# Pre-norm graph attention, two graph convolutions, then windowed LSTM passes

A Trainium2 kernel in raw Bass, and a series of changes to it. Each change is traced through the code, then its result is given.

Five engine programs run in one block, ordered only by semaphores; `X_GROUPS` tiles the input with `QUARTER` equal to 16, so there are 64 tiles and `PAIRS` is 16. `ticks` software-pipelines `phase_a` (first layer norm and graph attention) over pairs of graphs on the scalar, vector and tensor engines: integer ticks first, then a `Fori` loop unrolled by three, then a tail. In the first four tail ticks each engine also runs `phase_b`, which does the second norm, the two graph convolutions and a one-step LSTM, and it then finishes `phase_b` alone. The Pool engine turns the statistics counted by `stats_ok` into scales and shifts and reports them on `ln_ok`. LSTM rounds for windows of 2, 3 and 4 steps follow on split high and low parts, and the result is added into `xs` and stored.

## The inputs

The reference program's inputs, by name, type and shape:

~~~text
x: float32 [32, 256, 128]
adj: float32 [256, 256]
L0_gnn_W: float32 [128, 128]
L0_gnn_a: float32 [256, 1]
L1_gnn_Wg0: float32 [128, 128]
L1_gnn_bg0: float32 [128]
L1_gnn_Wg1: float32 [128, 128]
L1_gnn_bg1: float32 [128]
L1_gnn_Wih: float32 [4, 512, 128]
L1_gnn_Whh: float32 [4, 512, 128]
L1_gnn_bih: float32 [4, 512]
L1_gnn_bhh: float32 [4, 512]
~~~

## The kernel

This version passes the check below. Parts that the changes do not touch are left out, as marked.

~~~python
import concourse.bass as bass
from concourse import mybir
from contextlib import ExitStack
def preln_gat_gcn_lstm_kernel(
    nc: bass.Bass,
    x: bass.AP,
    adj: bass.AP,
    adj_t: bass.AP,
    w_gat: bass.AP,
    w_gat_t: bass.AP,
    a_gat: bass.AP,
    w_gcn0: bass.AP,
    b_gcn0: bass.AP,
    w_gcn1: bass.AP,
    b_gcn1: bass.AP,
    w_ih_t: bass.AP,
    w_hh_t: bass.AP,
    b_ih_t: bass.AP,
    b_hh_t: bass.AP,
    out: bass.AP,
):
    fp32 = mybir.dt.float32
    fp32r = mybir.dt.float32r
    ALU = mybir.AluOpType
    ACT = mybir.ActivationFunctionType
    B, N, D = x.shape
    P = 128
    assert D == P and N == 2 * P
    TILES = B * N // P
    PAIRS = B // 2
    NODES = B * N
    QUARTER = TILES // 4
    X_GROUPS = [(0, 8), (8, 8)] + [(c * QUARTER, QUARTER) for c in range(1, 4)]
    PN = 2 * N
    EPS = 1e-5
    SLOPE = 0.2
    MASKED = -1e30
    SKIPS = 4
    GCN_LOADS = 10
    GATES = 4
    I, F, G, O = range(GATES)
# ... lines 42 to 44 left out
    with ctx:
        def sb(name, shape, dt=fp32):
            return ctx.enter_context(nc.sbuf_tensor(name, shape, dt))
        def sem(name):
            return ctx.enter_context(nc.semaphore(name))
# ... lines 50 to 92 left out
        with ExitStack() as early:
            def sb_early(name, shape):
                return early.enter_context(nc.sbuf_tensor(name, shape, fp32))
# ... lines 96 to 103 left out
        with ExitStack() as parts_end:
            h_lo = parts_end.enter_context(nc.sbuf_tensor("h_lo", [P, NODES], fp32r))
# ... lines 106 to 108 left out
        R_C, R_TC, R_IG, R_H = 4, 5, 6, 7
        def one_row(r):
            return lw[:, 1, r, :]
        ps = ctx.enter_context(nc.psum_tensor("ps", [P, 8, 512], fp32))
# ... lines 113 to 150 left out
        a_PT = sem("a_PT")
        a_pT = sem("a_pT")
        a_att = sem("a_att")
        a_x1 = sem("a_x1")
        b_v = sem("b_v")
        b_mm = [None] + [sem(f"b_mm{s}") for s in range(1, 5)]
        b_hi = [sem(f"b_hi{s}") for s in range(5)]
        b_lo = [sem(f"b_lo{s}") for s in range(5)]
# ... lines 159 to 161 left out
        one_h = sem("one_h")
        one_hi = sem("one_hi")
        one_lo = sem("one_lo")
        c_gate = [sem(f"c_gate{q}") for q in range(2)]
        c_act = [sem(f"c_act{q}") for q in range(2)]
        c_h = [sem(f"c_h{q}") for q in range(2)]
        c_ig = [sem(f"c_ig{q}") for q in range(2)]
        c_fc = [sem(f"c_fc{q}") for q in range(2)]
        c_cell = [sem(f"c_cell{q}") for q in range(2)]
        c_hi = [sem(f"c_hi{q}") for q in range(2)]
        c_lo = [sem(f"c_lo{q}") for q in range(2)]
        d_T = sem("d_T")
        d_out = sem("d_out")
        stored = sem("stored")
        BESIDE = 4
        def ticks(eng, depth, unroll, body, first=0, beside=None):
            def alive(t):
                return lambda s: 0 <= t - s < PAIRS
            lead = depth + 1 + (PAIRS - depth - 1) % unroll
            for t in range(first, lead):
                body(t, t, alive(t))
            with eng.Fori(0, (PAIRS - lead) // unroll) as it:
                for k in range(unroll):
                    body(it * unroll + (lead + k), lead + k, lambda s: True)
            for t in range(PAIRS, PAIRS + depth):
                body(t, t, alive(t))
                if beside and t - PAIRS < BESIDE:
                    beside(t - PAIRS, t - PAIRS, alive(t - PAIRS))
        def lstm_rounds(eng, its, body):
            body(0, True)
            with eng.Fori(1, its) as it:
                body(it, False)
        def after(eng, s, n, least):
            if isinstance(n, int):
                if n > least:
                    eng.wait_ge(s, n)
            else:
                eng.wait_ge(s, n)
        LSTM = [(2, 4), (3, 4), (4, 8)]
        def lstm_shape(p, nb):
            return N // p, nb * (N // p), B // (2 * nb)
        def gates_of(p):
            return GATES * p - 1
# ... lines 205 to 214 left out
        LAST = LSTM[-1][0]
        def parts_of(p):
            return p - 1 if p == LAST else p
        def count(it, per, base, back=0):
            return it * per + (base - back * per)
        def open_step(idx, it, first):
            if not first:
                return idx, it, 1
            return (idx - 1, lstm_shape(*LSTM[idx - 1])[2], 1) if idx > 0 else None
        def chunk_starts(eng, it, nb, back=0):
            starts = [count(it, 2 * nb * N, par * nb * N, back) for par in range(2)]
            return starts if isinstance(it, int) else [eng.snap(s) for s in starts]
        def window_cols(buf, p, nb, start, k):
            nw = N // p
            v = buf[:, bass.ds(start, nb * N)]
            if N % p == 0:
                return v.rearrange("f (w s) -> f w s", s=p)[:, :, k]
            v = v.rearrange("f (b t) -> f b t", b=nb)[:, :, k:k + (nw - 1) * p + 1:p]
            return v.rearrange("f b w -> f w b")
        def like_cols(buf2d, p, nb):
            nw, cols, _ = lstm_shape(p, nb)
            v = buf2d[:, 0:cols]
            if N % p == 0:
                return v
            return v.rearrange("f (w b) -> f w b", b=nb)
        block = ctx.enter_context(nc.Block())
        @block.sync
        def _(sp):
            for (lo, cnt), arrived in zip(X_GROUPS, x_in):
                sp.dma_start(xs[:, lo:lo + cnt, :], x_v[:, lo:lo + cnt, :]).then_inc(arrived, 16)
            sp.dma_start(wraw[:, 0], w_ih_t).then_inc(lstm_w_in, 16)
            sp.dma_start(wraw[:, 1], w_hh_t).then_inc(lstm_w_in, 16)
            with sp.Fori(0, PAIRS // 2) as q:
                sp.wait_ge(d_out, q * 2 + 1)
                sp.dma_start(out_v[:, bass.ds(q * 8, 4), :], xs[:, bass.ds(q * 8, 4), :]).then_inc(stored, 16)
            sp.wait_ge(stored, 16 * PAIRS)
        @block.gpsimd
        def _(pool):
            n = 0
            def done(ins):
                nonlocal n
                n += 1
                ins.then_inc(pool_step, 1)
                pool.wait_ge(pool_step, n)
# ... lines 259 to 265 left out
            done(nc.gpsimd.memset(half[:, :], -0.5))
            def norm_scale(which, lo, cnt):
                st = stats[:, which, lo:lo + cnt, :]
                me, qe, mo, qo = st[:, :, 1], st[:, :, 2], st[:, :, 4], st[:, :, 5]
# ... lines 270 to 279 left out
                done(nc.gpsimd.tensor_scalar(b, b, -0.5, 0.0, ALU.mult, ALU.add))
                nc.gpsimd.tensor_tensor(sh, b, sc, ALU.mult).then_inc(ln_ok, cnt // 4)
                pool.wait_ge(ln_ok, which * PAIRS + (lo + cnt) // 4)
            for lo, cnt in X_GROUPS:
                pool.wait_ge(stats_ok, lo + cnt)
                norm_scale(0, lo, cnt)
            pool.wait_ge(gcn_w_in, GCN_LOADS * 16)
# ... lines 287 to 304 left out
            for c in range(4):
                pool.wait_ge(stats_ok, TILES + (c + 1) * QUARTER)
                norm_scale(1, c * QUARTER, QUARTER)
        @block.scalar
        def _(act):
# ... lines 310 to 322 left out
            def normalise(which, q, which_tiles, s_v):
                for k in which_tiles:
                    i = q * 4 + k
                    ins = nc.scalar.activation(v_norm[:, k, :],
                                               xs[:, bass.ds(i, 1), :].rearrange("p o f -> p (o f)"), ACT.Relu,
                                               scale=scale[:, which, bass.ds(i, 1)],
                                               bias=shift[:, which, bass.ds(i, 1)])
                ins.then_inc(s_v, 1)
            def phase_a(t, ph, live):
                if live(1):
                    act.wait_ge(a_T, t)
                    after(act, a_W, t - 1, 0)
                    nc.scalar.activation(hT[:, :], psT, ACT.Relu).then_inc(a_hT, 1)
                if live(0):
                    if isinstance(t, int):
                        act.wait_ge(ln_ok, t + 1 if t < 6 else PAIRS)
                    after(act, a_T, t, 0)
                    normalise(0, t, (2, 3), a_ya)
                if live(2):
                    m = (ph - 2) % 3
                    act.wait_ge(a_bias, t - 1)
                    after(act, a_P, t - 2, 0)
                    for k in range(4):
                        nc.scalar.activation(e_low[:, k], score[:, m, k], ACT.Exp, scale=SLOPE,
                                             bias=ebias[:, m, k, 1:2])
                        ins = nc.scalar.activation(e_one[:, k], score[:, m, k], ACT.Exp,
                                                   bias=ebias[:, m, k, 0:1])
                    ins.then_inc(a_exp, 1)
                if live(1):
                    act.wait_ge(a_W, t)
                    after(act, a_att, t - 3, 0)
                    nc.scalar.activation(
                        wh[:, (ph - 1) % 3, :, 0:D + 1].rearrange("p (b u) f -> p b u f", b=2),
                        psW.rearrange("p b (u f) -> p b u f", u=2), ACT.Copy).then_inc(a_wh, 1)
                if live(3):
                    act.wait_ge(a_PT, t - 2)
                    after(act, a_att, t - 3, 0)
                    nc.scalar.activation(pT[:, :, :].rearrange("p k i -> p (k i)"),
                                         psPT.rearrange("p b n -> p (b n)"), ACT.Copy).then_inc(a_pT, 1)
            act.wait_ge(ones_ok, 1)
            def phase_b(t, ph, live):
                if live(6):
                    act.wait_ge(one_cell, t - 5)
                    nc.scalar.activation(one_row(R_TC), one_row(R_C), ACT.Tanh).then_inc(one_act, 1)
                if live(5):
                    for j, g in enumerate((I, G, O)):
                        act.wait_ge(one_gate, t * 3 + (j + 1 - 15))
                        if g == O:
                            after(act, one_h, t - 5, 0)
                        nc.scalar.activation(one_row(g), ps[:, 4 + g, :], ACT.Tanh if g == G else ACT.Sigmoid,
                                             bias=bl[:, g:g + 1]).then_inc(one_act, 1)
                for s in (4, 3, 2, 1):
                    if not live(s):
                        continue
                    act.wait_ge(b_mm[s], t - s + 1)
                    if s == 4:
                        dst = h_hi[:, bass.ds((t - 4) * PN, PN)]
                    else:
                        dst = s_hi[:, s, :]
                        after(act, b_mm[s + 1], t - s, 0)
                    nc.scalar.activation(dst, ps[:, s - 1, :], ACT.Copy if s in (1, 3) else ACT.Relu).then_inc(b_hi[s], 1)
                if live(0):
                    after(act, b_lo[0], t, 0)
                    if isinstance(t, int) and t == 0:
                        act.wait_ge(a_T, PAIRS)
                    act.wait_ge(ln_ok, t + (PAIRS + 1))
                    normalise(1, t, range(4), b_v)
            ticks(act, 4, 3, phase_a, beside=phase_b)
            ticks(act, 6, 1, phase_b, first=BESIDE)
            act.wait_ge(wl_ok, 2)
            def cell_tanh(idx, it, back, k, par):
                p, nb = LSTM[idx]
                cols = lstm_shape(p, nb)[1]
                act.wait_ge(c_cell[par], count(it, p, h_base[p] + k + 1, back))
                nc.scalar.activation(lw[:, par, R_TC, 0:cols], lw[:, par, R_C, 0:cols], ACT.Tanh
                                     ).then_inc(c_act[par], 1)
            for idx, (p, nb) in enumerate(LSTM):
                nw, cols, its = lstm_shape(p, nb)
                def one(it, first):
                    def gate(k, par, g):
                        j = ([I, G, O] if k == 0 else [I, G, F, O]).index(g)
                        before = 0 if k == 0 else 3 + 4 * (k - 1)
                        act.wait_ge(c_gate[par], count(it, gates_of(p), gate_base[p] + before + j + 1))
                        if k == 0 and g == O:
                            after(act, c_h[par], count(it, p, h_base[p]), 0)
                        nc.scalar.activation(lw[:, par, g, 0:cols], ps[:, 4 * par + g, 0:cols],
                                             ACT.Tanh if g == G else ACT.Sigmoid,
                                             bias=bl[:, (p - 1) * GATES + g:(p - 1) * GATES + g + 1]
                                             ).then_inc(c_act[par], 1)
                    for g in (I, G, O):
                        gate(0, 0, g)
                    if open_step(idx, it, first):
                        q_idx, q_it, back = open_step(idx, it, first)
                        cell_tanh(q_idx, q_it, back, LSTM[q_idx][0] - 1, 1)
                    cell_tanh(idx, it, 0, 0, 0)
                    if first and idx == 0:
                        act.wait_ge(one_h, PAIRS)
                    for g in (I, G, O):
                        gate(0, 1, g)
# ... lines 422 to 427 left out
                                cell_tanh(idx, it, 0, k, par)
                lstm_rounds(act, its, one)
            p, nb = LSTM[-1]
            cell_tanh(len(LSTM) - 1, lstm_shape(p, nb)[2], 1, p - 1, 1)
            with act.Fori(0, PAIRS // 2) as q:
                act.wait_ge(d_out, q * 2 + 2)
                act.dma_start(out_v[:, bass.ds(q * 8 + 4, 4), :], xs[:, bass.ds(q * 8 + 4, 4), :]).then_inc(stored, 16)
        @block.vector
        def _(dve):
            n = 0
            def done(ins):
                nonlocal n
                n += 1
                ins.then_inc(dve_step, 1)
                dve.wait_ge(dve_step, n)
            def first_statistics(c, part):
                dve.wait_ge(x_in[c], 16)
                for k in range(8):
                    i = X_GROUPS[c][0] + part * 8 + k
                    nc.vector.bn_stats(stats[:, 0, i, :], xs[:, i, :]).then_inc(stats_ok, 1)
            first_statistics(0, 0)
            first_statistics(1, 0)
            dve.wait_ge(wa_ps, 1)
            nc.vector.tensor_copy(wext[:, D:D + 1], ps[:, 0, 0:1])
            nc.vector.tensor_copy(wa2[:, :], ps[:, 0, 1:2].to_broadcast([P, P])).then_inc(wa_ok, 1)
            first_statistics(2, 0)
            dve.wait_ge(adj_in, 16)
            done(nc.vector.tensor_scalar(adj_neg[:, :, :], adj_raw[:, :, :], 0.0, MASKED, ALU.is_equal, ALU.mult))
            def adj_parts():
                dve.wait_ge(adjT_in, 16)
                done(nc.vector.tensor_copy(adjT_hi[:, :, :], adjT_raw[:, :, :]))
                nc.vector.tensor_tensor(adjT_lo[:, :, :], adjT_raw[:, :, :], adjT_hi[:, :, :].bitcast(fp32),
                                        ALU.subtract).then_inc(adjT_ok, 1)
            def row_sum_parts():
                dve.wait_ge(rs_ps, 1)
                nc.vector.tensor_copy(rs_full[:, :].bitcast(fp32r), ps[:, 7, 0:N]).then_inc(rs_full_ok, 1)
                dve.wait_ge(rs_full_ok, 1)
                nc.vector.tensor_copy(rs_parts[0:64], rs_full[0:64])
                nc.vector.tensor_tensor(rs_parts[64:96], ps[64:96, 7, 0:N], rs_full[64:96], ALU.subtract
                                        ).then_inc(rs_ok, 1)
            base = n + 1
            def phase_a(t, ph, live):
                def statistics(k):
                    if live(5):
                        if k == 0:
                            dve.wait_ge(a_x1, (t - 5) * 2 + 2)
                        i = (t - 5) * 4 + k
                        nc.vector.bn_stats(stats[:, 1, bass.ds(i, 1), :].rearrange("p o s -> p (o s)"),
                                           xs[:, bass.ds(i, 1), :].rearrange("p o f -> p (o f)")
                                           ).then_inc(stats_ok, 1)
                if live(2):
                    m = (ph - 2) % 3
                    a1 = wh[:, m, :, D]
                    dve.wait_ge(a_wh, t - 1)
                    dve.wait_ge(a_t, t - 1)
                    nc.vector.tensor_tensor(vtop[:, :], m2[:, m, :], a1, ALU.add).then_inc(dve_step, 1)
                    statistics(0)
                    dve.wait_ge(dve_step, (t - 2) * 3 + (base + 1))
                    nc.vector.tensor_scalar(vneg[:, :], vtop[:, :], -SLOPE, None, ALU.mult).then_inc(dve_step, 1)
                    statistics(1)
                    dve.wait_ge(dve_step, (t - 2) * 3 + (base + 2))
                    nc.vector.scalar_tensor_tensor(negm[:, :], vtop[:, :], -1.0, vneg[:, :], ALU.mult,
                                                   ALU.min).then_inc(dve_step, 1)
                    statistics(2)
                    dve.wait_ge(dve_step, (t - 2) * 3 + (base + 3))
                    nc.vector.tensor_tensor(ebias[:, m, :, 0], a1, negm[:, :], ALU.add)
                    nc.vector.scalar_tensor_tensor(ebias[:, m, :, 1], a1, SLOPE, negm[:, :], ALU.mult,
                                                   ALU.add).then_inc(a_bias, 1)
                    statistics(3)
                else:
                    for k in range(4):
                        statistics(k)
                if live(0):
                    after(dve, a_T, t, 0)
                    if isinstance(t, int):
                        dve.wait_ge(ln_ok, t + 1 if t < 6 else PAIRS)
                    for k in range(2):
                        i = t * 4 + k
                        ins = nc.vector.tensor_scalar(v_norm[:, k, :],
                                                      xs[:, bass.ds(i, 1), :].rearrange("p o f -> p (o f)"),
                                                      scale[:, 0, bass.ds(i, 1)], shift[:, 0, bass.ds(i, 1)],
                                                      ALU.mult, ALU.add)
                    ins.then_inc(a_yd, 1)
                if live(4):
# ... lines 512 to 516 left out
                    for k in range(4):
                        if k == 3 and live(1):
                            dve.wait_ge(a_S, t)
                        xt = xs[:, bass.ds((t - 4) * 4 + k, 1), :].rearrange("p o f -> p (o f)")
                        ins = nc.vector.scalar_tensor_tensor(xt, pa[:, k // 2, k % 2, 0:D], rinv[:, k:k + 1], xt,
                                                             ALU.mult, ALU.add)
# ... lines 523 to 525 left out
                        dve.wait_ge(a_S, t)
                    m = (ph - 1) % 3
                    for k in range(4):
                        b, u = k // 2, k % 2
                        ins = nc.vector.tensor_tensor_reduce(
                            out=score[:, m, k], in0=psS[:, b * N:(b + 1) * N], in1=adj_neg[:, u, :], scale=1.0,
                            scalar=-3e38, op0=ALU.add, op1=ALU.max, accum_out=m2[:, m, k:k + 1])
                    ins.then_inc(a_t, 1)
                if live(2):
                    dve.wait_ge(a_exp, t - 1)
                    after(dve, a_PT, t - 2, 0)
                    nc.vector.tensor_tensor(prob[:, :, :], e_one[:, :, :], e_low[:, :, :],
                                            ALU.max).then_inc(a_P, 1)
                if isinstance(t, int) and t == 1:
                    adj_parts()
                if isinstance(t, int) and t == 3:
                    row_sum_parts()
                if isinstance(t, int) and t < 5:
                    first_statistics((t + 5) // 2, (t + 1) % 2)
            def phase_b(t, ph, live):
                if live(6):
                    hi, lo = (h[:, bass.ds((t - 6) * PN, PN)] for h in (h_hi, h_lo))
                    dve.wait_ge(one_act, t * 4 - 20)
                    after(dve, one_lo, t - 6, 0)
                    nc.vector.tensor_tensor(one_row(R_H), one_row(O), one_row(R_TC), ALU.mult).then_inc(one_h, 1)
                    dve.wait_ge(one_h, t - 5)
                    nc.vector.tensor_copy(hi, one_row(R_H)).then_inc(one_hi, 1)
                if live(5):
                    dve.wait_ge(one_act, t * 4 - 18)
                    nc.vector.tensor_tensor(one_row(R_C), one_row(I), one_row(G), ALU.mult).then_inc(one_cell, 1)
                if live(6):
                    dve.wait_ge(one_hi, t - 5)
                    nc.vector.tensor_tensor(lo, one_row(R_H), hi.bitcast(fp32), ALU.subtract).then_inc(one_lo, 1)
                for s in (4, 3, 2, 1):
                    if not live(s):
                        continue
                    dve.wait_ge(b_hi[s], t - s + 1)
                    if s == 4:
                        hi = h_hi[:, bass.ds((t - 4) * PN, PN)]
                        dst = h_lo[:, bass.ds((t - 4) * PN, PN)]
                    else:
                        hi, dst = s_hi[:, s, :], s_lo[:, s, :]
                        after(dve, b_mm[s + 1], t - s, 0)
                    if s in (1, 3):
                        ins = nc.vector.tensor_tensor(dst, ps[:, s - 1, :], hi.bitcast(fp32), ALU.subtract)
                    else:
                        ins = nc.vector.scalar_tensor_tensor(dst, ps[:, s - 1, :], 0.0, hi.bitcast(fp32), ALU.max,
                                                             ALU.subtract)
                    ins.then_inc(b_lo[s], 1)
                if live(0):
                    v = v_norm[:, :, :].rearrange("p k f -> p (k f)")
                    dve.wait_ge(b_v, t + 1)
                    after(dve, b_mm[1], t, 0)
                    nc.vector.tensor_copy(s_hi[:, 0, :], v).then_inc(b_hi[0], 1)
                    dve.wait_ge(b_hi[0], t + 1)
                    nc.vector.tensor_tensor(s_lo[:, 0, :], v, s_hi[:, 0, :].bitcast(fp32),
                                            ALU.subtract).then_inc(b_lo[0], 1)
            ticks(dve, 5, 3, phase_a, beside=phase_b)
            ticks(dve, 6, 1, phase_b, first=BESIDE)
            def row(par, r, cols):
                return lw[:, par, r, 0:cols]
            def acts(idx, it, back, par, k, n_):
                p = LSTM[idx][0]
                before = 0 if k == 0 else 4 + 5 * (k - 1)
                dve.wait_ge(c_act[par], count(it, gates_of(p) + p, act_base[p] + before + n_, back))
            def places(idx, starts, par, k):
                p, nb = LSTM[idx]
                cols = lstm_shape(p, nb)[1]
                if k < p - 1:
                    return s_hi[:, par, 0:cols], s_lo[:, par, 0:cols], lambda v: v[:, 0:cols]
                return (window_cols(h_hi, p, nb, starts[par], k), window_cols(h_lo, p, nb, starts[par], k),
                        lambda v: like_cols(v, p, nb))
            def part_hi(idx, it, back, starts, k, par):
                hi, lo, shaped = places(idx, starts, par, k)
                acts(idx, it, back, par, k, 4 if k == 0 else 5)
                nc.vector.tensor_tensor(hi, shaped(lw[:, par, O, :]), shaped(lw[:, par, R_TC, :]), ALU.mult
                                        ).then_inc(c_hi[par], 1)
            def full_h(idx, it, back, k, par):
                cols = lstm_shape(*LSTM[idx])[1]
                nc.vector.tensor_tensor(row(par, R_H, cols), row(par, O, cols), row(par, R_TC, cols), ALU.mult
                                        ).then_inc(c_h[par], 1)
            def part_lo(idx, it, back, starts, k, par):
                p = LSTM[idx][0]
                hi, lo, shaped = places(idx, starts, par, k)
                dve.wait_ge(c_hi[par], count(it, parts_of(p), h_base[p] + k + 1, back))
                dve.wait_ge(c_h[par], count(it, p, h_base[p] + k + 1, back))
                nc.vector.tensor_tensor(lo, shaped(lw[:, par, R_H, :]), hi.bitcast(fp32), ALU.subtract
                                        ).then_inc(c_lo[par], 1)
            def result_h(idx, it, back, starts, par):
                p, nb = LSTM[idx]
                acts(idx, it, back, par, p - 1, 5)
                nc.vector.tensor_tensor(window_cols(h32, p, nb, starts[par], p - 1),
                                        lw[:, par, O, 0:lstm_shape(p, nb)[1]],
                                        lw[:, par, R_TC, 0:lstm_shape(p, nb)[1]], ALU.mult).then_inc(c_h[par], 1)
            def join(idx, starts, k, par):
                p, nb = LSTM[idx]
                hi, lo = (window_cols(h, p, nb, starts[par], k).bitcast(fp32) for h in (h_hi, h_lo))
                nc.vector.tensor_tensor(window_cols(h32, p, nb, starts[par], k), hi, lo, ALU.add)
# ... lines 624 to 639 left out
            for idx, (p, nb) in enumerate(LSTM):
                nw, cols, its = lstm_shape(p, nb)
                def one(it, first):
                    starts = chunk_starts(dve, it, nb)
                    cell(idx, it, 0, 0)
# ... lines 645 to 673 left out
            def add_pair(q):
                dve.wait_ge(d_T, q + 1)
                xq = xs[:, bass.ds(q * 4, 4), :].rearrange("p k f -> p (k f)")
                nc.vector.tensor_tensor(xq, ps[:, q % 4 if isinstance(q, int) else par, :], xq, ALU.add
                                        ).then_inc(d_out, 1)
# ... lines 679 to 686 left out
        def _(pe):
            pe.wait_ge(gat_w_in, 32)
            nc.tensor.matmul(ps[:, 0, 0:2], wt[:, :], a12[:, :], start=True, stop=True).then_inc(wa_ps, 1)
            pe.wait_ge(ident_ok, 1)
            pe.wait_ge(wa_ok, 1)
            pe.wait_ge(wext_in, 16)
            def adj_row_sums():
                pe.wait_ge(ones_ok, 1)
                pe.wait_ge(adjT_ok, 1)
                for j in range(4):
                    u, part = j % 2, (adjT_hi, adjT_lo)[j // 2]
                    ins = nc.tensor.matmul(ps[:, 7, 0:N], ones[:, :], part[:, u, :], start=(j == 0), stop=(j == 3))
                ins.then_inc(rs_ps, 1)
            def phase_a(t, ph, live):
                if isinstance(t, int) and t == 3:
                    adj_row_sums()
                if isinstance(t, int) and t == 4:
                    pe.wait_ge(rs_ok, 1)
                if live(4):
                    pe.wait_ge(a_pT, t - 3)
                    after(pe, a_x1, (t - 4) * 2, 0)
                    for b in range(2):
                        for ui in range(2):
                            for uj in range(2):
                                ins = nc.tensor.matmul(psA[:, b, ui * (D + 2):(ui + 1) * (D + 2)],
                                                       pT[:, 2 * b + uj, ui * P:(ui + 1) * P],
                                                       wh[:, (ph - 4) % 3, 2 * b + uj, :],
                                                       start=(uj == 0), stop=(uj == 1))
                    ins.then_inc(a_att, 1)
                if live(1):
                    pe.wait_ge(a_hT, t)
                    after(pe, a_t, t - 1, 0)
                    nc.tensor.matmul(psS, wa2[:, :], hT[:, :], start=True, stop=True).then_inc(a_S, 1)
                    after(pe, a_wh, t - 1, 0)
                    for k in range(4):
                        ins = nc.tensor.matmul(psW[:, k // 2, (k % 2) * (D + 1):(k % 2 + 1) * (D + 1)],
                                               hT[:, k * P:(k + 1) * P], wext[:, :], start=True, stop=True)
                    ins.then_inc(a_W, 1)
                if live(3):
                    pe.wait_ge(a_P, t - 2)
                    after(pe, a_pT, t - 3, 0)
                    for k in range(4):
                        b, ui = k // 2, k % 2
                        for uj in range(2):
                            ins = nc.tensor.transpose(psPT[:, b, uj * N + ui * P:uj * N + (ui + 1) * P],
                                                      prob[:, k, uj * P:(uj + 1) * P], ident[:, :])
                    ins.then_inc(a_PT, 1)
                if live(0):
                    pe.wait_ge(a_yd, t + 1)
                    pe.wait_ge(a_ya, t + 1)
                    after(pe, a_hT, t, 0)
                    for k in range(4):
                        ins = nc.tensor.transpose(psT[:, k * P:(k + 1) * P], v_norm[:, k, :], ident[:, :])
                    ins.then_inc(a_T, 1)
            def product(dst, w, v, start, stop):
                for n_, (a, b) in enumerate(((w[0], v[0]), (w[1], v[0]), (w[0], v[1]))):
                    ins = nc.tensor.matmul(dst, a, b, start=start and n_ == 0, stop=stop and n_ == 2)
                return ins
            def parts(s):
                return s_hi[:, s, :], s_lo[:, s, :]
            def phase_b(t, ph, live):
                if live(5):
                    if isinstance(t, int) and t == 5:
                        pe.wait_ge(a_pT, PAIRS)
                        pe.wait_ge(a_x1, 2 * PAIRS)
                        pe.wait_ge(wl_ok, 2)
                    pe.wait_ge(b_lo[4], t - 4)
                    after(pe, one_act, t * 4 - 21, 0)
                    c = bass.ds((t - 5) * PN, PN)
                    for g in (I, G, O):
                        w = slice(g * D, (g + 1) * D)
                        product(ps[:, 4 + g, :], (wl_hi[:, 0, 0, w], wl_lo[:, 0, 0, w]), (h_hi[:, c], h_lo[:, c]),
                                True, True).then_inc(one_gate, 1)
                for s in (4, 3, 2, 1):
                    if not live(s):
                        continue
                    after(pe, b_lo[s], t - s, 0)
                    if isinstance(t, int) and t == s:
                        pe.wait_ge((a_hT, a_wh, a_wh, a_t)[s - 1], PAIRS)
                    pe.wait_ge(b_lo[s - 1], t - s + 1)
                    hi, lo = parts(s - 1)
                    if isinstance(t, int) and t == 2 and s == 2:
                        pe.wait_ge(b_ok, 1)
                    if s == 2:
                        product(ps[:, s - 1, :], (wg_hi[:, 0, :], wg_lo[:, 0, :]), (hi, lo), True, False)
                        for b in range(2):
                            ins = nc.tensor.matmul(ps[:, s - 1, b * N:(b + 1) * N], b0_parts[:, :], rs_parts[:, :],
                                                   start=False, stop=(b == 1))
                    elif s == 3:
                        nc.tensor.matmul(ps[:, s - 1, :], ones[0:64, :], b1_parts[:, :, :].rearrange("p k f -> p (k f)"),
                                         start=True, stop=False)
                        for k in range(4):
                            c = slice(k * P, (k + 1) * P)
                            ins = product(ps[:, s - 1, c], (hi[:, c], lo[:, c]), (wg_hi[:, 1, :], wg_lo[:, 1, :]),
                                          False, k == 3)
                    else:
                        for b in range(2):
                            for u in range(2):
                                c = slice((2 * b + u) * P, (2 * b + u + 1) * P)
                                ins = product(ps[:, s - 1, b * N:(b + 1) * N], (hi[:, c], lo[:, c]),
                                              (adjT_hi[:, u, :], adjT_lo[:, u, :]), u == 0, u == 1)
                    ins.then_inc(b_mm[s], 1)
            ticks(pe, 4, 3, phase_a, beside=phase_b)
            ticks(pe, 6, 1, phase_b, first=BESIDE)
            for idx, (p, nb) in enumerate(LSTM):
                nw, cols, its = lstm_shape(p, nb)
                def one(it, first):
                    starts = chunk_starts(pe, it, nb)
                    for k in range(p):
                        for par in range(2):
                            gates = [I, G, O] if k == 0 else [I, G, F, O]
                            if first and idx == 0 and k == 0:
                                if par == 0:
                                    for s in range(1, 5):
                                        pe.wait_ge(b_lo[s], PAIRS)
                                else:
                                    pe.wait_ge(one_act, 4 * PAIRS - 1)
                            if k == 0 and par == 0 and idx == 0:
                                pe.wait_ge(one_lo, it * nb + nb)
                            if k == 0 and par == 0 and idx > 0:
                                pp, pnb = LSTM[idx - 1]
                                for q in range(2):
                                    pe.wait_ge(c_lo[q], it * (pp * nb // pnb) + (h_base[pp] + pp * nb // pnb))
                            a_n = count(it, gates_of(p) + p, act_base[p] + (0 if k == 0 else 5 * k - 1))
                            if k == 0:
                                seen = [I, G, F, O]
                            else:
                                seen = [I, G, O] if k == 1 else [I, G, F, O]
                            def w(m, g):
                                c = slice(g * D, (g + 1) * D)
                                return wl_hi[:, m, p - 1, c], wl_lo[:, m, p - 1, c]
# ... lines 818 to 824 left out
                            if k > 0:
# ... lines 826 to 832 left out
                                for g in gates:
                                    nc.tensor.matmul(ps[:, 4 * par + g, 0:cols], w(1, g)[0], s_lo[:, par, 0:cols],
                                                     start=False, stop=True).then_inc(c_gate[par], 1)
                lstm_rounds(pe, its, one)
            last_chunk = PAIRS - LSTM[-1][1] // 2
# ... lines 838 to 851 left out
def kernel(x, adj, L0_gnn_W, L0_gnn_a, L1_gnn_Wg0, L1_gnn_bg0, L1_gnn_Wg1, L1_gnn_bg1, L1_gnn_Wih, L1_gnn_Whh,
# ... lines 853 to 868 left out
    for name, a in ins.items():
        arrays[f"in_{name}"] = a
        args.append(nc.dram_tensor(f"in_{name}", a.shape, mybir.dt.from_np(a.dtype), kind="ExternalInput").ap())
    args.append(nc.dram_tensor("result", x.shape, mybir.dt.from_np(x.dtype), kind="ExternalOutput").ap())
# ... lines 873 to 876 left out
~~~

## The check

Each version is built for the chip and then run in the instruction-level simulator with its race detector on. The run must end, and the outputs must be finite and agree with the reference within bounds. A version can fail by a data race (a PSUM bank conflict among them), a semaphore race, a deadlock, NaN or inf, wrong values, a read of memory that it has not written, or a refusal by the build. The simulator fills memory that was never written with NaN and refuses most reads of bytes that still belong to an earlier tile.

## Change 1, to the kernel above

~~~diff
--- before.py
+++ after.py
@@ -357,8 +357,10 @@
                 if live(3):
                     act.wait_ge(a_PT, t - 2)
                     after(act, a_att, t - 3, 0)
-                    nc.scalar.activation(pT[:, :, :].rearrange("p k i -> p (k i)"),
-                                         psPT.rearrange("p b n -> p (b n)"), ACT.Copy).then_inc(a_pT, 1)
+                    for b in range(2):
+                        ins = nc.scalar.activation(pT[:, 2 * b:2 * b + 2, :].rearrange("p k i -> p (k i)"),
+                                                   psPT[:, b, :], ACT.Copy)
+                    ins.then_inc(a_pT, 1)
             act.wait_ge(ones_ok, 1)
             def phase_b(t, ph, live):
                 if live(6):
@@ -440,19 +442,22 @@
                 n += 1
                 ins.then_inc(dve_step, 1)
                 dve.wait_ge(dve_step, n)
-            def first_statistics(c, part):
+            def first_statistics(c):
+                lo, cnt = X_GROUPS[c]
                 dve.wait_ge(x_in[c], 16)
-                for k in range(8):
-                    i = X_GROUPS[c][0] + part * 8 + k
-                    nc.vector.bn_stats(stats[:, 0, i, :], xs[:, i, :]).then_inc(stats_ok, 1)
-            first_statistics(0, 0)
-            first_statistics(1, 0)
+                with dve.Fori(0, cnt // 8) as it:
+                    for k in range(8):
+                        i = it * 8 + (lo + k)
+                        nc.vector.bn_stats(stats[:, 0, bass.ds(i, 1), :].rearrange("p o s -> p (o s)"),
+                                           xs[:, bass.ds(i, 1), :].rearrange("p o f -> p (o f)")
+                                           ).then_inc(stats_ok, 1)
+            first_statistics(0)
             dve.wait_ge(wa_ps, 1)
             nc.vector.tensor_copy(wext[:, D:D + 1], ps[:, 0, 0:1])
             nc.vector.tensor_copy(wa2[:, :], ps[:, 0, 1:2].to_broadcast([P, P])).then_inc(wa_ok, 1)
-            first_statistics(2, 0)
             dve.wait_ge(adj_in, 16)
             done(nc.vector.tensor_scalar(adj_neg[:, :, :], adj_raw[:, :, :], 0.0, MASKED, ALU.is_equal, ALU.mult))
+            first_statistics(1)
             def adj_parts():
                 dve.wait_ge(adjT_in, 16)
                 done(nc.vector.tensor_copy(adjT_hi[:, :, :], adjT_raw[:, :, :]))
@@ -465,8 +470,10 @@
                 nc.vector.tensor_copy(rs_parts[0:64], rs_full[0:64])
                 nc.vector.tensor_tensor(rs_parts[64:96], ps[64:96, 7, 0:N], rs_full[64:96], ALU.subtract
                                         ).then_inc(rs_ok, 1)
-            base = n + 1
+            base = n + 2
             def phase_a(t, ph, live):
+                if isinstance(t, int) and t == 0:
+                    adj_parts()
                 def statistics(k):
                     if live(5):
                         if k == 0:
@@ -538,10 +545,10 @@
                                             ALU.max).then_inc(a_P, 1)
                 if isinstance(t, int) and t == 1:
                     adj_parts()
+                if isinstance(t, int) and t < 3:
+                    first_statistics(t + 2)
                 if isinstance(t, int) and t == 3:
                     row_sum_parts()
-                if isinstance(t, int) and t < 5:
-                    first_statistics((t + 5) // 2, (t + 1) % 2)
             def phase_b(t, ph, live):
                 if live(6):
                     hi, lo = (h[:, bass.ds((t - 6) * PN, PN)] for h in (h_hi, h_lo))
~~~

The change splits the scalar pT copy by b, makes first_statistics a per-group Fori loop issued at new points, calls adj_parts at t == 0 as well as t == 1, and sets base to n + 2. Two things are to be checked: whether every write of adjT_hi and adjT_lo is ordered against their other accesses, and whether base matches the dve_step count when phase_a first writes vtop.

The first `adj_parts` opens vector tick 0 and the second comes near the end of tick 1. In each, `done` waits out the copy into `adjT_hi` before the subtraction reads it, and the subtraction into `adjT_lo` raises `adjT_ok`, to 1 and then 2. `adj_row_sums` reads both at tensor tick 3, and its `pe.wait_ge(adjT_ok, 1)` is met by the first call alone. The second call is ordered by tensor tick 2, where `pe.wait_ge(a_yd, t + 1)` asks for 3. The third `a_yd` comes from a vector instruction queued behind that call, and the Trainium skill's PSUM page makes the VectorE queue a strict FIFO. Between the two calls, vector tick 1 waits for `a_S` at 1, which reaches back through `a_hT` and `a_T` to the first `a_yd`, queued behind the first subtraction. So the second call does not overlap the first, and both end before any matmul reads.

`n` is 1 when `base` is set, after `adj_neg`, so `base` is 3. The two `done` calls bring `dve_step` to 2 and 3. At tick 2 `vtop` makes it 4, and the wait is 0 * 3 + (3 + 1).

The statistics loops take one trip for 8 tiles and two for 16. `stats_ok` passes 8, 16, 32, 48 and 64, the Pool's order, by tick 2.

Verdict: it passes the check.

Result: the version passed the check.

## Change 2, to the kernel above

~~~diff
--- before.py
+++ after.py
@@ -174,7 +174,7 @@
         d_out = sem("d_out")
         stored = sem("stored")
         BESIDE = 4
-        def ticks(eng, depth, unroll, body, first=0, beside=None):
+        def ticks(eng, depth, unroll, body, first=0, beside=None, beside_first=False):
             def alive(t):
                 return lambda s: 0 <= t - s < PAIRS
             lead = depth + 1 + (PAIRS - depth - 1) % unroll
@@ -184,9 +184,11 @@
                 for k in range(unroll):
                     body(it * unroll + (lead + k), lead + k, lambda s: True)
             for t in range(PAIRS, PAIRS + depth):
-                body(t, t, alive(t))
+                steps = [(body, t)]
                 if beside and t - PAIRS < BESIDE:
-                    beside(t - PAIRS, t - PAIRS, alive(t - PAIRS))
+                    steps.insert(0 if beside_first else 1, (beside, t - PAIRS))
+                for run, u in steps:
+                    run(u, u, alive(u))
         def lstm_rounds(eng, its, body):
             body(0, True)
             with eng.Fori(1, its) as it:
@@ -387,7 +389,7 @@
                         act.wait_ge(a_T, PAIRS)
                     act.wait_ge(ln_ok, t + (PAIRS + 1))
                     normalise(1, t, range(4), b_v)
-            ticks(act, 4, 3, phase_a, beside=phase_b)
+            ticks(act, 4, 3, phase_a, beside=phase_b, beside_first=True)
             ticks(act, 6, 1, phase_b, first=BESIDE)
             act.wait_ge(wl_ok, 2)
             def cell_tanh(idx, it, back, k, par):
@@ -580,7 +582,7 @@
                     dve.wait_ge(b_hi[0], t + 1)
                     nc.vector.tensor_tensor(s_lo[:, 0, :], v, s_hi[:, 0, :].bitcast(fp32),
                                             ALU.subtract).then_inc(b_lo[0], 1)
-            ticks(dve, 5, 3, phase_a, beside=phase_b)
+            ticks(dve, 5, 3, phase_a, beside=phase_b, beside_first=True)
             ticks(dve, 6, 1, phase_b, first=BESIDE)
             def row(par, r, cols):
                 return lw[:, par, r, 0:cols]
@@ -786,7 +788,7 @@
                                 ins = product(ps[:, s - 1, b * N:(b + 1) * N], (hi[:, c], lo[:, c]),
                                               (adjT_hi[:, u, :], adjT_lo[:, u, :]), u == 0, u == 1)
                     ins.then_inc(b_mm[s], 1)
-            ticks(pe, 4, 3, phase_a, beside=phase_b)
+            ticks(pe, 4, 3, phase_a, beside=phase_b, beside_first=True)
             ticks(pe, 6, 1, phase_b, first=BESIDE)
             for idx, (p, nb) in enumerate(LSTM):
                 nw, cols, its = lstm_shape(p, nb)
~~~

The change adds a beside_first flag to ticks, and the scalar, vector and tensor engines now run phase_b before phase_a in each shared tail tick. Two things are to be checked: whether every phase_b wait is met by work that its producer issues without needing a later step of the waiter, and whether phase_a's uses of v_norm and the ps banks end before phase_b overwrites them.

In `phase_a`, a wait at tick t asks the other engines only for ticks up to t: for example `a_bias` at t - 1 comes from vector tick t. All three engines now run the same tail order: `phase_b(0)`, `phase_a(16)`, `phase_b(1)`, `phase_a(17)` and on. Scalar `phase_b(0)` needs `a_T` at 16, from tensor tick 15, and `ln_ok` at 17, which needs `stats_ok` at 80, reached by vector tick 8. It raises `b_v` to 1 before scalar `phase_a(16)`, so the vector wait is met. Tensor `phase_b(1)` asks for `a_hT` at 16, from scalar `phase_a(16)`, already ahead of it. Each `b_mm`, `b_hi` and `b_lo` wait names the same or an earlier `phase_b` step, and the `b_lo` waits of the tensor and scalar engines name earlier steps only, so no circle forms.

Tensor transposes are the `phase_a` readers of `v_norm`. The sixteenth `a_T` follows the last of them, and `live(0)` is false at t = 16. For the ps banks, stages 1 to 4 start with waits for `PAIRS` on `a_hT`, `a_wh`, `a_wh` and `a_t`, which the last reads of `psT`, `psW` and `psS` raise. Both reuses come after the old reads.

Verdict: it passes the check.

Result: the version passed the check.

## Change 3, to the kernel above

~~~diff
--- before.py
+++ after.py
@@ -357,8 +357,10 @@
                 if live(3):
                     act.wait_ge(a_PT, t - 2)
                     after(act, a_att, t - 3, 0)
-                    nc.scalar.activation(pT[:, :, :].rearrange("p k i -> p (k i)"),
-                                         psPT.rearrange("p b n -> p (b n)"), ACT.Copy).then_inc(a_pT, 1)
+                    for b in range(2):
+                        ins = nc.scalar.activation(pT[:, 2 * b:2 * b + 2, :].rearrange("p k i -> p (k i)"),
+                                                   psPT[:, b, :], ACT.Copy)
+                    ins.then_inc(a_pT, 1)
             act.wait_ge(ones_ok, 1)
             def phase_b(t, ph, live):
                 if live(6):
~~~

The change replaces the single scalar activation that copies psPT into pT with two activations, one per b, and puts the a_pT increment on the second. Two things are to be checked: whether the two slices pair each psPT[:, b, :] with the pT rows that the attention matmuls read, and whether one a_pT increment covers both copies for the tensor engine's read of pT and rewrite of psPT.

The transposes write `psPT[:, b, uj * N + ui * P:uj * N + (ui + 1) * P]`, and the attention matmuls read `pT[:, 2 * b + uj, ui * P:(ui + 1) * P]`. With N at 256, `psPT[:, b, :]` is 512 columns: uj = 0 fills the first 256 and uj = 1 the rest. The slice `pT[:, 2 * b:2 * b + 2, :]` flattens to rows 2b and 2b + 1 of 256 each, in that order. Both values of b together cover all four rows, so each half lands where its reader looks.

Both activations stand behind the same `a_PT` and `a_att` waits, so neither reads `psPT` early nor overwrites `pT` under a matmul. `a_pT` still rises once per `live(3)` tick, to t - 2, and reaches 16 over ticks 3 to 18. The tensor engine waits for t - 3 both before reading `pT` and before transposing into `psPT` again. The increment sits on the second activation. The Trainium skill's PSUM page states that ScalarE's queue is a strict FIFO and that such an update fires on completion, so the count stands for both copies.

Verdict: it passes the check.

Result: the version passed the check.

## Change 4, on top of change 2

~~~diff
--- before.py
+++ after.py
@@ -389,7 +389,7 @@
                         act.wait_ge(a_T, PAIRS)
                     act.wait_ge(ln_ok, t + (PAIRS + 1))
                     normalise(1, t, range(4), b_v)
-            ticks(act, 4, 3, phase_a, beside=phase_b, beside_first=True)
+            ticks(act, 4, 3, phase_a, beside=phase_b)
             ticks(act, 6, 1, phase_b, first=BESIDE)
             act.wait_ge(wl_ok, 2)
             def cell_tanh(idx, it, back, k, par):
~~~

The change drops beside_first=True from the scalar engine's ticks call, so that engine runs phase_a before phase_b in shared tail ticks while the vector and tensor engines keep phase_b first. Two things are to be checked: whether the scalar wait on a_bias at t == PAIRS and the vector wait on b_v in phase_b can both be met, and whether v_norm is free when normalise rewrites it.

At t = 16 the scalar engine now enters `phase_a(16)` first. Its `live(1)` part finds `a_T` at 16 and raises `a_hT` to 16. Its `live(2)` part then executes `act.wait_ge(a_bias, t - 1)`, which asks for 15. Vector tick t raises `a_bias` to t - 1, so after vector tick 15 the count is 14, and the fifteenth increment belongs to vector `phase_a(16)`. The vector engine runs `phase_b(0)` before that tick and executes `dve.wait_ge(b_v, t + 1)`, which asks for 1. The only producer of `b_v` is `normalise(1, t, range(4), b_v)` in scalar `phase_b`, whose first step is behind scalar `phase_a(16)`. Scalar waits for vector, vector waits for scalar, with `b_v` at 0 and `a_bias` at 14.

`v_norm` itself is free: sixteen transposing ticks have raised `a_T` to `PAIRS`. But `normalise` is never reached. The tensor engine completes `phase_a(16)` and stops in `phase_b(1)` on `b_lo[0]` at 1, which only vector `phase_b(0)` raises. The Pool holds `stats_ok` at 64 + 44 = 108 and needs 112 for the third quarter. Nothing can move.

Verdict: it deadlocks.

Result: the version deadlocked.

~~~text
DeadlockException: Deadlock detected!
simulate(): machine quiescent with 40 timeline(s) still parked — deadlock:
  core 0 I-2151: parked on SemWait { wait: SyncWait { sync_type: semaphore, id: 141, ant_name: Some("b_v"), wait_mode: sem_ge_imm, wait_value: Some(1), wait_reg: None }, receive_overhead_ns: 7 }
  core 0 I-2153: parked on DeviceAcquire { device: Engine { engine: DVE, component: WAIT_STAGE }, role: OTHER, parts: DeviceParts { mask: 65535, mode: 0 } }
  core 0 I-2155: parked on DeviceAcquire { device: Engine { engine: DVE, component: WAIT_STAGE }, role: OTHER, parts: DeviceParts { mask: 65535, mode: 0 } }
  core 0 I-287: parked on SemWait { wait: SyncWait { sync_type: semaphore, id: 123, ant_name: Some("stats_ok"), wait_mode: sem_ge_imm, wait_value: Some(112), wait_reg: None }, receive_overhead_ns: 35 }
[cut]
~~~
